# Graph message passing with gated edges and normalised node layers

A Trainium2 kernel in raw Bass, and a series of changes to it. Each change is traced through the code, then its result is given.

The kernel gathers node rows for each edge, forms messages and scatters their sums into node rows. `dense12` runs two matrix layers over `NB` blocks of 512 rows: each block is split into a high and a low part for three-product matmuls, and batch statistics come from VectorE. `dense3` adds the residual in four rotating PSUM buffers `pN`, applies two row normalisations through `u` and `o`, and stores the rows; `edges1` then treats the edge targets. Many buffers share bytes with `K.sums` through `same_place`. The engines run separate instruction streams, ordered by counting semaphores such as `product`, `lo_done`, `rs_done` and `o_done`.

## The inputs

The reference program's inputs, by name, type and shape:

~~~text
x: float32 [50000, 256]
src: int32 [12500]
dst: int32 [12500]
edge_attr_256: float32 [12500, 256]
edge_attr_256_n2: float32 [12500, 256]
edge_type_2: int32 [12500]
L0_gnn_W_pre: float32 [256, 256]
L0_gnn_b_pre: float32 [256]
L0_gnn_W1: float32 [256, 256]
L0_gnn_b1: float32 [256]
L0_gnn_g1: float32 [256]
L0_gnn_be1: float32 [256]
L0_gnn_W2: float32 [256, 256]
L0_gnn_b2: float32 [256]
L0_gnn_g2: float32 [256]
L0_gnn_be2: float32 [256]
L1_gnn_W_rel: float32 [2, 256, 256]
L1_gnn_b_rel: float32 [2, 256]
L1_gnn_W_ih: float32 [1024, 256]
L1_gnn_b_ih: float32 [1024]
L1_gnn_b_hh: float32 [1024]
L1_gnn_W1: float32 [128, 256]
L1_gnn_b1: float32 [128]
L1_gnn_W2: float32 [128, 128]
L1_gnn_b2: float32 [128]
L1_gnn_W3: float32 [256, 128]
L1_gnn_b3: float32 [256]
~~~

## The kernel

This version passes the check below. Parts that the changes do not touch are left out, as marked.

~~~python
from dataclasses import dataclass
from contextlib import ExitStack, contextmanager
import numpy as np
import concourse.bass as bass
from concourse import mybir
F32 = mybir.dt.float32
F32R = mybir.dt.float32r
I32 = mybir.dt.int32
U8 = mybir.dt.uint8
ALU = mybir.AluOpType
ACT = mybir.ActivationFunctionType
P = 128
F = 256
FP = 260
C = F // P
J = 4
HELD, KEPT = 4, 17
KEPT_WEIGHTS, KEPT_FREE, FREE_USED = 3, 2, 512
HELD_SUMS = 16
HOLD = HELD + HELD_SUMS
THIRD, THIRDS = 32, 2
B = J * P
EPS = 1e-5
NO_NODE = -5.0
REL, IH, M1, M2, M3, NBLK = 0, 8, 20, 22, 23, 25
GATES = 3
GATE_ROWS = (0, 2, 3)
COLS = 34
# ... lines 29 to 48 left out
def mm3(pe, out, lhs, rhs, first, last):
    pe.matmul(out, lhs[0], rhs[0], start=first, stop=False)
    pe.matmul(out, lhs[0], rhs[1], start=False, stop=False)
    return pe.matmul(out, lhs[1], rhs[0], start=False, stop=last)
@contextmanager
def stage_semaphores(nc):
# ... lines 55 to 57 left out
    nc.all_engine_barrier()
def wait(engine, semaphore, value):
    if not (isinstance(value, int) and value <= 0):
        engine.wait_ge(semaphore, value)
def halves(i):
    return ((2 * i, 0), (2 * i + 1, 1))
def quarters(i):
    return tuple((4 * i + q, q) for q in range(4))
def batch_steps(engine, n, step, ahead):
    loops = (n - ahead) // 4
    for k in range(-4, 4):
# ... lines 69 to 74 left out
def batch_of(n):
    return lambda k: not isinstance(k, int) or 0 <= k < n
def w3(w):
    return w[:, M3:M3 + C].rearrange("p b o -> p (b o)")
# ... lines 79 to 90 left out
def edges0(nc, A, K, S, c, used, block):
    def sb(name, shape, dt=F32):
        return c.enter_context(nc.sbuf_tensor(name, shape, dt))
    def sem(name):
        used.append(nc.alloc_semaphore(name))
        return used[-1]
# ... lines 97 to 139 left out
    EB = S.EB
    SIDE = 6
    @block.sync
    def _(sp):
        def load_attr(k):
            if k >= 4:
                sp.wait_ge(lo_done, k - 3)
            sp.dma_start(attr[:, k % 4], A["attr_t"][k]).then_inc(attr_full[k % 4], 16)
        def load_bases(k):
# ... lines 149 to 192 left out
    def _(pool):
        bound = pool.to_reg(S.N - 1)
        def gather(k):
            if k >= 3:
                pool.wait_ge(turned, k - 2)
            for j in range(J):
                t = k * J + j
                pool.indirect_dma_start(
                    out=edge[:, k % 3, j], out_offset=None, in_=A["x"],
                    in_offset=bass.IndirectOffsetOnAxis(ap=K.src[:, t:t + 1], axis=0),
                    bounds_check=bound, oob_is_err=False).then_inc(edge_full[k % 3], 16)
        pool.memset(K.ident[:], 0.0).then_inc(zeroed, 1)
        pool.wait_ge(zeroed, 1)
        pool.affine_select(out=K.ident[:], in_=K.ident[:], compare_op=ALU.not_equal, fill=1.0, base=0,
                           pattern=[[-1, P]], channel_multiplier=1).then_inc(consts, 1)
        pool.wait_ge(src_full, 16)
        for k in range(3):
            gather(k)
        pool.iota(slot[:], pattern=[[P, S.TC]], base=S.N, channel_multiplier=1).then_inc(consts, 1)
        pool.iota(end_i[:], pattern=[[0, 1]], base=B, channel_multiplier=B).then_inc(consts, 1)
        pool.iota(begin_i[:], pattern=[[B, S.NB]], base=0, channel_multiplier=0).then_inc(consts, 1)
        pool.iota(K.part_i[:], pattern=[[0, 1]], base=0, channel_multiplier=1).then_inc(consts, 1)
        pool.memset(K.minus_half[:], -0.5).then_inc(consts, 1)
        for k in range(3, EB):
            gather(k)
    @block.tensor
    def _(pe):
        def turn(k):
            pe.wait_ge(edge_full[k % 3], 64 * (k // 3 + 1))
            if k >= 2:
                pe.wait_ge(added, k - 1)
            for cc in range(C):
                for j in range(J):
                    last = pe.transpose(pT[k % 2][:, cc, j * P:(j + 1) * P], edge[:, k % 3, j, cc * P:(cc + 1) * P],
                                        K.ident[:])
            last.then_inc(turned, 1)
# ... lines 229 to 335 left out
    def _(dve):
# ... lines 337 to 351 left out
        def message(k):
            dve.wait_ge(bases_full[k % 3], 16 * (k // 3 + 1))
            dve.wait_ge(gelu_done, k + 1)
            dve.tensor_tensor(out=msg[:, k % 3], in0=msg[:, k % 3], in1=bases[:, k % 3], op=ALU.mult).then_inc(msg_done, 1)
        def sums(k):
            dve.wait_ge(msg_done, k + 1)
            if k == 0:
# ... lines 359 to 366 left out
        def base_row():
            then(dve.memset(hid4[:], 0.0))
            dve.wait_ge(gates_on, 3)
            dve.tensor_tensor(out=cell[:], in0=gate[:, 0], in1=gate[:, 1], op=ALU.mult).then_inc(cell_done, 1)
            dve.wait_ge(gates_on, 4)
            then(dve.tensor_tensor(out=hid[:], in0=gate[:, 2], in1=cell_t[:], op=ALU.mult))
            dve.tensor_copy(hid4[:], hid[:].rearrange("p (c o) -> p c o", o=1).to_broadcast([P, C, 4])).then_inc(side_ready, 1)
        def first_mlp():
            dve.tensor_scalar(out=a1[:], in0=pS[:, 0, 0:4], scalar1=K.m_b[:, 0:1], scalar2=0.0,
                              op0=ALU.add, op1=ALU.max).then_inc(side_ready, 1)
        def second_mlp():
            dve.tensor_scalar(out=a2[:], in0=pS[:, 0, 0:1].to_broadcast([P, P]), scalar1=K.m_b[:, 1:2], scalar2=0.0,
                              op0=ALU.add, op1=ALU.max).then_inc(side_ready, 1)
        def third_mlp():
            then(dve.tensor_tensor(out=K.base[:], in0=pS[:, 0], in1=b3[:], op=ALU.add))
# ... lines 382 to 395 left out
        def message_biases():
# ... lines 397 to 399 left out
            then(dve.tensor_tensor(out=K.msg_b[:], in0=through[:, 0, :, 0], in1=K.rel_b[:, 0:C], op=ALU.add))
            dve.tensor_tensor(out=K.msg_db[:], in0=second_bias[:], in1=K.msg_b[:], op=ALU.subtract).then_inc(side_ready, 1)
        dve.wait_ge(run_full, 32)
        dve.tensor_tensor(out=run[:], in0=run_i[:], in1=before_i[:], op=ALU.is_equal).then_inc(run_done, 1)
        dve.wait_ge(w0_full, 16)
        dve.tensor_copy(K.w0_h[:], raw_w0).then_inc(w0_split, 1)
        dve.wait_ge(w0_split, 1)
        dve.tensor_tensor(out=K.w0_l[:], in0=raw_w0, in1=K.w0_h[:].bitcast(F32), op=ALU.subtract).then_inc(w0_split, 1)
        dve.wait_ge(w0_split, 2)
        add(0)
# ... lines 410 to 413 left out
        dve.tensor_tensor(out=K.gate_b[:], in0=K.cols[:, 0:GATES * C], in1=K.cols[:, GATES * C:2 * GATES * C],
                          op=ALU.add).then_inc(biases, 1)
        dve.wait_ge(index_full, 64)
        dve.wait_ge(rel_i_full, 16)
# ... lines 418 to 453 left out
def node_rows(t, S):
    full = t[0:(S.NB - 1) * B, :].rearrange("(n p j) f -> n p (j f)", p=P, j=J)
    def at(k):
        if isinstance(k, int) and k == S.NB - 1:
            return t[S.last_node:S.N, :].rearrange("(p j) f -> p (j f)", j=J)
# ... lines 459 to 464 left out
def bn_coefficients(sem, sb, K, which, stats, coef, name):
    mv, var, rstd, tmp = (sb(f"{name}_mv", [P, C, 2]), sb(f"{name}_var", [P, C]), sb(f"{name}_rstd", [P, C]),
                          sb(f"{name}_tmp", [P, 2, C]))
    part, third = sb(f"{name}_part", [P, THIRDS, C, 2]), sem(f"{name}_third")
    step, var_ready, rstd_ready, ready = (sem(f"{name}_step"), sem(f"{name}_var_ready"), sem(f"{name}_rstd_ready"),
                                          sem(f"{name}_ready"))
    b, g, be = (K.bn[:, 3 * which + n] for n in range(3))
    def on_vector_part(dve, n):
        for cc in range(C):
            last = dve.bn_aggr(part[:, n, cc], stats[:, cc, n * THIRD:(n + 1) * THIRD].rearrange("p n s -> p (n s)"))
        last.then_inc(third, 1)
        dve.wait_ge(third, n + 1)
        if n == THIRDS - 1:
            for m in range(THIRDS):
                to = stats[:, :, THIRDS * THIRD - 1, 3 * m:3 * m + 3]
                dve.memset(to[:, :, 0:1], float(THIRD * B))
                dve.tensor_copy(to[:, :, 1:2], part[:, m, :, 0:1])
                last = dve.tensor_scalar(out=to[:, :, 2:3], in0=part[:, m, :, 1:2], scalar1=float(THIRD * B), scalar2=None, op0=ALU.mult)
            last.then_inc(third, 1)
    def on_vector(dve):
        dve.wait_ge(third, THIRDS + 1)
        for cc in range(C):
            last = dve.bn_aggr(mv[:, cc], stats[:, cc, THIRDS * THIRD - 1:].rearrange("p n s -> p (n s)"))
        last.then_inc(step, 1)
        dve.wait_ge(step, 1)
        dve.tensor_scalar(out=var[:], in0=mv[:, :, 1], scalar1=EPS, scalar2=None, op0=ALU.add).then_inc(var_ready, 1)
        dve.tensor_tensor(out=tmp[:, 0], in0=mv[:, :, 0], in1=b, op=ALU.add).then_inc(step, 1)
        dve.wait_ge(step, 2)
        dve.tensor_tensor(out=tmp[:, 1], in0=b, in1=tmp[:, 0], op=ALU.subtract)
        dve.wait_ge(rstd_ready, 1)
        dve.tensor_tensor(out=coef[:, 0], in0=g, in1=rstd[:], op=ALU.mult).then_inc(step, 1)
        dve.wait_ge(step, 3)
        dve.tensor_tensor(out=tmp[:, 0], in0=tmp[:, 1], in1=coef[:, 0], op=ALU.mult).then_inc(step, 1)
        dve.wait_ge(step, 4)
        dve.tensor_tensor(out=coef[:, 1], in0=tmp[:, 0], in1=be, op=ALU.add).then_inc(ready, 1)
    def on_pool(pool):
        pool.wait_ge(var_ready, 1)
        pool.tensor_tensor(out=rstd[:], in0=var[:], in1=K.minus_half[:, 0:C], op=ALU.pow).then_inc(rstd_ready, 1)
    return ready, on_vector_part, on_vector, on_pool
# ... lines 504 to 526 left out
def dense12(nc, A, K, S, c, used, block, first):
    def sb(name, shape, dt=F32):
        return c.enter_context(nc.sbuf_tensor("d_" + name, shape, dt))
    def sem(name):
        used.append(nc.alloc_semaphore("d_" + name))
        return used[-1]
    NB, ET = S.NB, S.ET
    early = ET * 3 // 4
    assert HELD_SUMS * J <= early
    passes = [(1, k) for k in range(NB)] + [(2, (NB - HOLD + n) % NB) for n in range(NB)]
    loads = [g for g, (layer, k) in enumerate(passes) if layer == 1 or k < NB - HOLD]
    stores = [g for g, (layer, k) in enumerate(passes) if (g < 2 * NB - KEPT if layer == 2 else k < NB - HOLD)]
    load_no, store_no = {g: n for n, g in enumerate(loads)}, {g: n for n, g in enumerate(stores)}
    ring = K.ring
    part_h, part_l, h, held, r, _ = K.shared_second
    pT, pH = K.pT, (K.pU, K.pS.rearrange("p j f -> p (j f)").rearrange("p (c e) -> p c e", c=C))
    halved_in = [sem(f"halved_in{n}") for n in range(4)]
    halved, row_read = sem("halved"), sem("row_read")
    full, stored = K.ring_full, [sem(f"stored{n}") for n in range(4)]
    turned, relu_done, hi_done, lo_done, product, stats_done, h_done = (
        sem("turned"), sem("relu"), sem("hi"), sem("lo"), sem("product"), sem("stats"), sem("h_done"))
    hi2_scalar, hi2_vector = sem("hi2_scalar"), sem("hi2_vector")
    coef = sb("coef", [P, 2, C])
    coef_ready, coef_part, coef_vector, coef_pool = bn_coefficients(sem, sb, K, 0, K.stats, coef, "bn1")
    coef2_ready, coef2_part, coef2_vector, coef2_pool = bn_coefficients(sem, sb, K, 1, K.stats2, K.coef2, "bn2")
    def layer2(g):
        return g >= NB
    def hi_on_scalar(g):
        return g % 3 == 0
    def bank(g):
        return (*pH, *pT)[(g - NB) % 4] if layer2(g) else pH[g % 2]
    def held_place(n):
        if n < HELD:
            return held[:, n]
        return K.sums[:, (n - HELD) * J:(n - HELD + 1) * J].rearrange("p j f -> p (j f)")
    def source(g):
        k = passes[g][1]
        return held_place(k - (NB - HOLD)) if k >= NB - HOLD else ring[:, load_no[g] % 4]
    def kept_at(n):
        raw_wl, free = K.shared_sums[5].rearrange("p b o -> p (b o)"), K.shared_sums[6][:, FREE_USED:]
        for space, size in ((held, HELD), (K.shared_sums[0], 4), (raw_wl, KEPT_WEIGHTS), (free, KEPT_FREE)):
            if n < size:
# ... lines 569 to 579 left out
    def _(sp):
        rows = node_rows(A["y"], S)
        def load(n):
            g = loads[n]
            layer, k = passes[g]
            if n < 4:
                sp.wait_ge(first.turned, S.EB)
            elif layer2(loads[n - 4]):
                sp.wait_ge(relu_done, loads[n - 4] - NB + 1)
            else:
                sp.wait_ge(turned, loads[n - 4] + 1)
            if layer == 2:
                sp.wait_ge(stored[k % 4], 16 * (k // 4 + 1))
                got = A["h1"][k]
            else:
                if k == S.late_block:
                    sp.wait_ge(K.copied, 16 * S.EB)
                needed = sp.value_load(K.need[0:1, k:k + 1], min_val=1, max_val=ET)
                sp.wait_ge(K.landed, needed)
                got = rows(k)
            sp.dma_start(ring[:, n % 4], got).then_inc(full[n % 4], 16)
        def store(n):
            g = stores[n]
            layer, k = passes[g]
            sp.wait_ge(h_done, g + 1)
            sp.dma_start(A["h2" if layer == 2 else "h1"][k], h[:, n % 4]).then_inc(stored[n % 4], 16)
        for n in range(4):
            load(n)
        for g in range(2 * NB + 3):
            if g in load_no and load_no[g] + 4 < len(loads):
                load(load_no[g] + 4)
            if g - 3 in store_no:
                store(store_no[g - 3])
    @block.gpsimd
    def _(pool):
        bound = pool.to_reg(S.N - 1)
        def take_back(t):
            pool.wait_ge(halved, t // J + 1)
            passed = pool.value_load(K.passed[0:1, t:t + 1], min_val=1, max_val=NB)
            pool.wait_ge(turned, passed)
            pool.sem_inc(row_read, 1)
            if t >= 4:
                pool.wait_ge(halved_in[t % 4], 16 * (t // 4))
            scatter_tile(pool, A, K, t, halved_in, bound)
        pool.wait_ge(first.need_done, 1)
        for t in range(ET + 4):
            if t >= 4:
                pool.wait_ge(K.added[t % 4], 16 * (t // 4))
                pool.sem_inc(K.landed, 1)
            if t < ET:
                pool.wait_ge(first.kept, t // J + 1)
                scatter_one(pool, A, K, S, t, K.added, bound)
        for t in range(early):
            take_back(t)
        coef_pool(pool)
        for t in range(early, ET):
            take_back(t)
        for q in range(4):
            pool.wait_ge(halved_in[q], 16 * ((ET - 1 - q) // 4 + 1))
    @block.tensor
    def _(pe):
        def turn(g):
            pe.wait_ge(full[g % 4], 16 * (g // 4 + 1))
            pe.wait_ge(*((lo_done, g - 1) if g >= 2 else (first.added, S.EB)))
            for cc in range(C):
                for j in range(J):
                    at = j * F + cc * P
                    last = pe.transpose(pT[g % 2][:, cc, j * P:(j + 1) * P], ring[:, g % 4, at:at + P], K.ident[:])
            last.then_inc(turned, 1)
        def multiply(g):
            w = 2 if layer2(g) else 1
            pe.wait_ge(lo_done, g + 1)
            if g < 2:
                pe.wait_ge(first.kept, S.EB)
            elif g < NB + 2:
                pe.wait_ge(h_done, g - 1)
            elif g >= NB + 4:
                pe.wait_ge(h_done, g - 3)
            for oc in range(C):
                for ic in range(C):
                    cols = slice(oc * P, (oc + 1) * P)
                    last = mm3(pe, bank(g)[:, oc], (K.w0_h[:, w, ic, cols], K.w0_l[:, w, ic, cols]),
                               (part_h[:, g % 2, ic], part_l[:, g % 2, ic]), ic == 0, ic == C - 1)
            last.then_inc(product, 1)
        turn(0)
        for g in range(2 * NB):
            if not layer2(g + 1):
                turn(g + 1)
            multiply(g)
    @block.scalar
    def _(act):
        for n in range(S.first_pieces + 5, S.EB):
            copy_piece(act, A, K, S, n)
        def hi(g):
            act.wait_ge(turned, g + 1)
            act.wait_ge(*((product, g - 1) if g >= 2 else (first.lo_done, S.EB)))
            act.activation(part_h[:, g % 2], pT[g % 2][:], ACT.Copy).then_inc(hi_done, 1)
        def relu(g):
            if g in load_no:
                act.wait_ge(full[load_no[g] % 4], 16 * (load_no[g] // 4 + 1))
            if g >= NB + 2:
                act.wait_ge(lo_done, g - 1)
            for cc in range(C):
                last = act.activation(r[:, g % 2, cc], source(g)[:, cc * B:(cc + 1) * B], ACT.Relu,
                                      bias=coef[:, 1, cc:cc + 1], scale=coef[:, 0, cc:cc + 1])
            last.then_inc(relu_done, 1)
        def hi2(g):
            if hi_on_scalar(g):
                act.wait_ge(relu_done, g - NB + 1)
                act.wait_ge(product, g - 1)
                act.activation(part_h[:, g % 2], r[:, g % 2], ACT.Copy).then_inc(hi2_scalar, 1)
        def out(g):
            act.wait_ge(stats_done, g + 1)
            if g in store_no and store_no[g] >= 4:
                act.wait_ge(stored[store_no[g] % 4], 16 * (store_no[g] // 4))
            free = passes[g][1] - (NB - HOLD) - HELD
            if not layer2(g) and free >= 0:
                for q in range(4):
                    act.wait_ge(halved_in[q], 16 * (free + 1))
            ringed = g - (2 * NB - 4)
            if ringed >= 0:
                act.wait_ge(stored[(len(stores) + ringed) % 4], 16 * ((len(stores) + ringed) // 4))
            if g == 2 * NB - KEPT + HELD:
                for q in range(4):
                    act.wait_ge(halved_in[q], 16 * ((ET - 1 - q) // 4 + 1))
            act.activation(target(g).rearrange("p (c n) -> p c n", c=C), bank(g)[:], ACT.Copy).then_inc(h_done, 1)
        def halve(n):
            act.wait_ge(K.landed, min((n + 1) * J, ET))
            piece = K.sums[:, n * J:(n + 1) * J]
            act.activation(piece, piece, ACT.Copy, scale=-0.5).then_inc(halved, 1)
        hi(0)
        hi(1)
        for g in range(1, NB + 1):
            if g + 1 < NB:
                hi(g + 1)
            out(g - 1)
            if g >= 8 and g % 3 == 2 and (g - 8) // 3 < S.EB:
                halve((g - 8) // 3)
        act.wait_ge(coef_ready, 1)
        for g in range(NB, NB + 2):
            relu(g)
            hi2(g)
        relu(NB + 2)
        for g in range(NB + 1, 2 * NB + 2):
            if g + 1 < 2 * NB:
                hi2(g + 1)
            if g >= NB + 2:
                out(g - 2)
            if g + 2 < 2 * NB:
                relu(g + 2)
    @block.vector
    def _(dve):
        def lo(g):
            dve.wait_ge(hi_done, g + 1)
            dve.tensor_tensor(out=part_l[:, g % 2], in0=pT[g % 2][:], in1=part_h[:, g % 2].bitcast(F32),
                              op=ALU.subtract).then_inc(lo_done, 1)
        def parts(g):
            on_scalar = sum(hi_on_scalar(n) for n in range(NB, g + 1))
            if hi_on_scalar(g):
                dve.wait_ge(hi2_scalar, on_scalar)
            else:
                dve.wait_ge(relu_done, g - NB + 1)
                dve.wait_ge(product, g - 1)
                dve.tensor_copy(part_h[:, g % 2], r[:, g % 2]).then_inc(hi2_vector, 1)
                dve.wait_ge(hi2_vector, g + 1 - NB - on_scalar)
            dve.tensor_tensor(out=part_l[:, g % 2], in0=r[:, g % 2], in1=part_h[:, g % 2].bitcast(F32),
                              op=ALU.subtract).then_inc(lo_done, 1)
        def stats(g):
            k, kept = passes[g][1], K.stats2 if layer2(g) else K.stats
            dve.wait_ge(product, g + 1)
            for cc in range(C):
                last = bn_stats_of(dve, kept[:, cc, k], bank(g)[:, cc], k == NB - 1, S)
            last.then_inc(stats_done, 1)
# ... lines 753 to 777 left out
def dense3(nc, A, K, S, c, used, block, second):
    def sb(name, shape, dt=F32):
        return c.enter_context(nc.sbuf_tensor(name, shape, dt))
    def sem(name):
        used.append(nc.alloc_semaphore(name))
        return used[-1]
    NB = S.NB
# ... lines 785 to 791 left out
    assert 320 + 2 * 4 * J <= FREE_USED
    h2_full, y_full, o_out = ([sem(f"d3_{name}{n}") for n in range(4)] for name in ("h2_full", "y_full", "o_out"))
    wl_full, wl_split, twice_done, pads_clear = sem("d3_wl_full"), sem("d3_wl_split"), sem("d3_twice"), sem("d3_pads")
    relu_done, summed, st1_done, u_done, st2_done, o_done = (
        sem("d3_relu"), sem("d3_summed"), sem("d3_st1"), sem("d3_u_done"), sem("d3_st2"), sem("d3_o_done"))
    v_done, rs_done, nb_done, root_kept = sem("d3_v_done"), sem("d3_rs_done"), sem("d3_nb_done"), sem("d3_root")
    def real(k):
        return 0 <= k < NB
    def batches(n):
        return n + 4
    @block.sync
    def _(sp):
        rows, out_rows = node_rows(A["y"], S), node_rows(A["out"], S)
        def load(k):
            if k >= KEPT:
                sp.wait_ge(relu_done, k - 3)
                sp.dma_start(h2[:, k % 4], A["h2"][order[k]]).then_inc(h2_full[k % 4], 16)
            if k >= 4:
                sp.wait_ge(summed, k - 3)
            sp.dma_start(y[:, k % 4], rows(order[k])).then_inc(y_full[k % 4], 16)
        def store(k):
            sp.wait_ge(o_done, k + 1)
            sp.wait_ge(root_kept, k + 1)
            some = slice(S.dup if order[k] == NB - 1 else 0, P)
            sp.dma_start(out_rows(order[k])[some], o[some, k % 4].rearrange("p j f -> p (j f)")).then_inc(o_out[k % 4], 16)
        for q in range(4):
            sp.wait_ge(second.halved_in[q], 16 * ((S.ET - 1 - q) // 4 + 1))
        for k in range(4):
            load(k)
        for q in range(4):
            sp.wait_ge(second.stored[q], 16 * ((second.stores - 1 - q) // 4 + 1))
        for k in range(NB + 3):
            if k + 4 < NB:
                load(k + 4)
            if k == NB // 2:
                sp.dma_start(raw_wl[:], A["wt"]).then_inc(wl_full, 16)
            if k >= 3:
                store(k - 3)
        for q in range(4):
            sp.wait_ge(o_out[q], 16 * ((NB - 1 - q) // 4 + 1))
    @block.tensor
    def _(pe):
        pe.wait_ge(twice_done, 1)
        for k in range(NB):
            pe.wait_ge(y_full[k % 4], 16 * (k // 4 + 1))
            if k >= 4:
                pe.wait_ge(u_done, k - 3)
            else:
                pe.wait_ge(second.h_done, 2 * NB - (3, 2, 0, 0)[k])
            for two in range(J // 2):
                pe.matmul(pN[k % 4][:, 2 * two:2 * two + 2].rearrange("p j f -> p (j f)"), twice[:],
                          y[:, k % 4, two * 2 * F:(two + 1) * 2 * F], start=True, stop=False)
            pe.wait_ge(relu_done, k + 1)
            for j in range(J):
                for cc in range(C):
                    last = pe.matmul(pN[k % 4][:, j, cc * P:(cc + 1) * P], r[:, k % 4, cc, j * P:(j + 1) * P], K.ident[:],
                                     start=False, stop=j % 2 == 1 and cc == C - 1)
            last.then_inc(summed, 1)
    @block.scalar
    def _(act):
        def relu(k):
            if k >= KEPT:
                act.wait_ge(h2_full[k % 4], 16 * ((k - KEPT) // 4 + 1))
            else:
                act.wait_ge(second.h_done, 2 * NB - KEPT + k + 1)
            if k >= 4:
                act.wait_ge(summed, k - 3)
            block_k = second.kept_at(k) if k < KEPT else h2[:, k % 4]
            for cc in range(C):
                last = act.activation(r[:, k % 4, cc], block_k[:, cc * B:(cc + 1) * B], ACT.Relu,
                                      bias=K.coef2[:, 1, cc:cc + 1], scale=K.coef2[:, 0, cc:cc + 1])
            last.then_inc(relu_done, 1)
        def normed(k):
            n = (k - 1) % 4
            act.wait_ge(nb_done, k + 1)
            act.wait_ge(u_done, k + 1)
            if k >= 4:
                act.wait_ge(o_out[k % 4], 16 * (k // 4))
            for j in range(J):
                last = act.activation(o[:, k % 4, j, 0:F], u[:, k % 3, j], ACT.Identity, bias=nb[:, n, j:j + 1],
                                      scale=rs[:, n, J + j:J + j + 1])
            last.then_inc(o_done, 1)
        act.wait_ge(second.coef_ready, 1)
        for k in range(6):
            relu(k)
        for k in range(NB):
            normed(k)
            if k + 6 < NB:
                relu(k + 6)
    @block.gpsimd
    def _(pool):
        pool.tensor_scalar(out=twice[:], in0=K.ident[:], scalar1=2.0, scalar2=None, op0=ALU.mult).then_inc(twice_done, 1)
        second.coef_pool(pool)
        pool.memset(o[:, :, :, F:FP], 0.0).then_inc(pads_clear, 1)
        pool.wait_ge(pads_clear, 1)
        for n in range(-3, NB - 1):
            a, b, at = n + 3, n + 1, n % 4
            now = slice(0 if real(a) else J, 2 * J if real(b) else J)
            if real(a):
                pool.wait_ge(st1_done, a + 1)
            if real(b):
                pool.wait_ge(st2_done, b + 1)
            if n >= 1:
                pool.wait_ge(u_done, n)
            if n >= 3:
                pool.wait_ge(o_done, n - 2)
            pool.tensor_scalar(out=v[:, at, now], in0=st[:, at, now, 2], scalar1=1.0 / F, scalar2=EPS,
                               op0=ALU.mult, op1=ALU.add).then_inc(v_done, 1)
            if real(b):
                pool.tensor_scalar(out=nm[:, at], in0=st[:, at, J:2 * J, 1], scalar1=-1.0, scalar2=None, op0=ALU.mult)
            pool.wait_ge(v_done, batches(n))
            pool.tensor_tensor(out=rs[:, at, now], in0=v[:, at, now], in1=K.minus_half[:, now], op=ALU.pow).then_inc(rs_done, 1)
            pool.wait_ge(rs_done, batches(n))
            if real(b):
                pool.tensor_tensor(out=nb[:, at], in0=nm[:, at], in1=rs[:, at, J:2 * J], op=ALU.mult).then_inc(nb_done, 1)
                if b >= 4:
                    pool.wait_ge(o_out[b % 4], 16 * (b // 4))
                pool.tensor_tensor(out=o[:, b % 4, :, F], in0=v[:, at, J:2 * J], in1=rs[:, at, J:2 * J],
                                   op=ALU.mult).then_inc(root_kept, 1)
    @block.vector
    def _(dve):
        def pairs(out, rows):
            for p in range(J // 2):
                last = dve.bn_stats(out[:, 2 * p:2 * p + 2].rearrange("p j s -> p (j s)"),
                                    rows[:, 2 * p:2 * p + 2].rearrange("p j f -> p f j"))
            return last
        def first(k):
            dve.wait_ge(summed, k + 1)
            if k >= 4:
                dve.wait_ge(rs_done, batches(k - 7))
            pairs(st[:, (k - 3) % 4, 0:J], pN[k % 4]).then_inc(st1_done, 1)
        def second(k):
            dve.wait_ge(rs_done, batches(k - 3))
            if k >= 3:
                dve.wait_ge(o_done, k - 2)
            for j in range(J):
                last = dve.scalar_tensor_tensor(out=u[:, k % 3, j], in0=pN[k % 4][:, j], scalar=rs[:, (k - 3) % 4, j:j + 1],
                                                in1=K.base[:], op0=ALU.mult, op1=ALU.add)
            last.then_inc(u_done, 1)
            dve.wait_ge(u_done, k + 1)
            pairs(st[:, (k - 1) % 4, J:2 * J], u[:, k % 3]).then_inc(st2_done, 1)
        for k in range(-3, NB - 1):
            if real(k + 3):
                first(k + 3)
            if real(k + 1):
                second(k + 1)
        dve.wait_ge(root_kept, NB)
        dve.wait_ge(wl_full, 16)
        dve.tensor_copy(K.wl_h[:], raw_wl[:]).then_inc(wl_split, 1)
        dve.wait_ge(wl_split, 1)
        dve.tensor_tensor(out=K.wl_l[:], in0=raw_wl[:], in1=K.wl_h[:].bitcast(F32), op=ALU.subtract)
def edges1(nc, A, K, S):
    with ExitStack() as c:
        used = c.enter_context(stage_semaphores(nc))
        def sb(name, shape, dt=F32):
            return c.enter_context(nc.sbuf_tensor(name, shape, dt))
        def sem(name):
            used.append(nc.alloc_semaphore("e1_" + name))
            return used[-1]
        def part(name, shape):
            return sb(name + "_h", shape, F32R), sb(name + "_l", shape, F32R)
        EB = S.EB
        HELD = 8
# ... lines 955 to 971 left out
        pX = c.enter_context(nc.psum_tensor("pX", [P, C, B], F32))
        pR = c.enter_context(nc.psum_tensor("pR", [P, C, B], F32))
        pG = c.enter_context(nc.psum_tensor("pG", [P, C, B], F32))
        pM = c.enter_context(nc.psum_tensor("pM", [P, C * B], F32))
# ... lines 976 to 994 left out
        def real(k):
            return 0 <= k < EB
# ... lines 997 to 1008 left out
        def _(sp):
            def load_has(k):
                if k >= 4:
                    sp.wait_ge(hid_done, C * 2 * (k - 3))
                    sp.wait_ge(summed, C * (k - 3))
                one = A["has_u8"][:, k * B:(k + 1) * B].rearrange("(a r) e -> a r e", a=1)
                sp.dma_start(has[:, k % 4], one.to_broadcast([P, 2, B])).then_inc(has_full[k % 4], 16)
                line = A["cont"][k * B:k * B + tiles(k) * P].rearrange("(a e) -> a e", a=1)
                sp.dma_start(cont[:, k % 4, wide(k)], line.to_broadcast([P, tiles(k) * P])).then_inc(cont_full[k % 4], 16)
            def source_rows(k):
                return A["x_src"][k * B:k * B + tiles(k) * P, :].rearrange("(j p) f -> p j f", p=P)
            def move_out(k):
                sp.wait_ge(picked[k % 2], 64 * (k // 2 - 2) + 16 * tiles(k))
                sp.dma_start(source_rows(k), bounce[:, k % 2, 0:tiles(k)]).then_inc(moved_out[k % 2], 16)
            def load_src(k):
                sp.wait_ge(moved_out[k % 2], 16 * (k // 2 - 1))
                sp.wait_ge(turned, k - 3)
                sp.dma_start(xs[:, k % 4, 0:tiles(k)], source_rows(k)).then_inc(xs_full[k % 4], 16)
            load_has(0)
            load_has(1)
            load_has(2)
            for k in range(-2, EB):
                if k >= 1 and k + 3 < EB:
                    load_src(k + 3)
                if k >= 0 and k + 3 < EB:
                    load_has(k + 3)
                for n in picks(k):
                    move_out(n)
        @block.gpsimd
        def _(pool):
# ... lines 1039 to 1064 left out
            def deviations(k):
# ... lines 1066 to 1070 left out
                pool.tensor_scalar(out=v[:, some], in0=st[:, some, 2], scalar1=1.0 / F, scalar2=EPS,
                                   op0=ALU.mult, op1=ALU.add).then_inc(v_done, 1)
                pool.wait_ge(v_done, k + 1)
                pool.tensor_tensor(out=rs[:, some], in0=v[:, some], in1=K.minus_half[:, some], op=ALU.pow).then_inc(rs_done, 1)
                pool.wait_ge(rs_done, k + 1)
                pool.tensor_tensor(out=nb[:, some], in0=nm[:, some], in1=rs[:, some], op=ALU.mult).then_inc(nb_done, 1)
            def store(k):
                pool.wait_ge(o_done, k + 1)
                for j in range(tiles(k)):
                    t = k * J + j
                    pool.indirect_dma_start(
                        out=A["out"], out_offset=bass.IndirectOffsetOnAxis(ap=K.target[:, t:t + 1], axis=0),
                        in_=o[:, k % HELD, j], in_offset=None, bounds_check=last_node,
                        oob_is_err=False).then_inc(o_out[k % HELD], 16)
            fetch_src(0)
            fetch_src(1)
# ... lines 1087 to 1118 left out
            def turn(k):
                pe.wait_ge(scaled, k + 1)
                if k >= 1:
                    pe.wait_ge(xt_lo, k)
                for cc in range(C):
                    for j in range(tiles(k)):
                        last = pe.transpose(pX[:, cc, j * P:(j + 1) * P], xs[:, k % 4, j, cc * P:(cc + 1) * P], K.ident[:])
                last.then_inc(turned, 1)
# ... lines 1127 to 1203 left out
        def _(act):
# ... lines 1205 to 1257 left out
            for k in range(-2, EB + 1):
# ... lines 1259 to 1270 left out
                if real(k):
# ... lines 1272 to 1277 left out
                    if k >= 1:
                        act.wait_ge(m1_done, k)
                    act.activation(hnp[0][:, :, wide(k)], hn[:, :, wide(k)], ACT.Copy).then_inc(hn_hi, 1)
                if real(k - 1):
                    normed(k - 1)
# ... lines 1283 to 1287 left out
        def _(dve):
            def low(parts, whole, k, hi_done, lo_done, count):
                at = (..., wide(k))
                dve.wait_ge(hi_done, count)
                dve.tensor_tensor(out=parts[1][at], in0=whole[at], in1=parts[0][at].bitcast(F32),
                                  op=ALU.subtract).then_inc(lo_done, 1)
            def hidden(k, r, oc):
                dve.wait_ge(has_full[k % 4], 16 * (k // 4 + 1))
                dve.wait_ge(rel_done, C * (2 * k + r) + oc + 1)
                dve.scalar_tensor_tensor(out=hid[r][:, oc, wide(k)], in0=pR[:, oc, wide(k)], scalar=K.minus_rel_b[:, r * C + oc:r * C + oc + 1],
                                         in1=has[:, k % 4, r, wide(k)], op0=ALU.max, op1=ALU.mult).then_inc(hid_done, 1)
            def add_bias(k, cc):
                dve.wait_ge(m_done, C * k + cc + 1)
# ... lines 1301 to 1303 left out
                dve.scalar_tensor_tensor(out=msg[:, k % 2, cc, wide(k)], in0=has[:, k % 4, 1, wide(k)], scalar=K.msg_db[:, cc:cc + 1],
                                         in1=pL[:, cc, wide(k)], op0=ALU.mult, op1=ALU.add).then_inc(biased, 1)
            def sums(k, cc):
                dve.wait_ge(cont_full[k % 4], 16 * (k // 4 + 1))
                dve.wait_ge(msg_done, C * k + cc + 1)
# ... lines 1309 to 1311 left out
                dve.tensor_tensor_scan(msg[:, k % 2, cc, wide(k)], cont[:, k % 4, wide(k)], msg[:, k % 2, cc, wide(k)], start,
                                       ALU.mult, ALU.add).then_inc(summed, 1)
            def sum_lo(k, cc):
                dve.wait_ge(agg_hi, C * k + cc + 1)
                dve.tensor_tensor(out=aggp[1][:, cc, wide(k)], in0=msg[:, k % 2, cc, wide(k)],
                                  in1=aggp[0][:, cc, wide(k)].bitcast(F32), op=ALU.subtract).then_inc(agg_lo, 1)
            for k in range(-2, EB + 1):
                if real(k):
# ... lines 1320 to 1351 left out
                if real(k - 1):
# ... lines 1353 to 1362 left out
                    if k >= 2:
                        dve.wait_ge(nb_done, k - 1)
                    some = slice(0, tiles(k - 1))
                    dve.tensor_tensor(out=u[:, some], in0=xd[:, (k - 1) % 2, some, 0:F], in1=pY[:, some],
                                      op=ALU.add).then_inc(u_done, 1)
                    dve.wait_ge(u_done, k)
                    for p in range(tiles(k - 1) // 2):
# ... lines 1370 to 1372 left out
                if real(k):
# ... lines 1374 to 1376 left out
                    dve.tensor_tensor(out=cell[:, :, wide(k)], in0=gate[0][:, :, wide(k)], in1=gate[1][:, :, wide(k)],
                                      op=ALU.mult).then_inc(cell_done, 1)
                if real(k + 2):
                    low(xt, pX, k + 2, xt_hi, xt_lo, k + 3)
                if real(k):
                    dve.wait_ge(gate_on, C * (GATES * k + GATES))
                    dve.wait_ge(cell_on, k + 1)
                    dve.tensor_tensor(out=hn[:, :, wide(k)], in0=gate[2][:, :, wide(k)], in1=cell_t[:, :, wide(k)],
                                      op=ALU.mult).then_inc(hn_done, 1)
                    low(hnp, hn, k, hn_hi, hn_lo, k + 1)
                if real(k + 1):
                    add_bias(k + 1, 0)
                    add_bias(k + 1, 1)
class Persistent:
    def __init__(self, nc, c, S):
        def sb(name, shape, dt=F32):
            return c.enter_context(nc.sbuf_tensor("k_" + name, shape, dt))
# ... lines 1394 to 1411 left out
        self.copied = c.enter_context(nc.semaphore("copied"))
        self.added = [c.enter_context(nc.semaphore(f"added{n}")) for n in range(4)]
        self.landed, self.rows_copied = c.enter_context(nc.semaphore("landed")), c.enter_context(nc.semaphore("rows_copied"))
        self.ring_full = [c.enter_context(nc.semaphore(f"ring_full{n}")) for n in range(4)]
        self.copies = sb("copies", [1, S.early_tiles], I32)
def build(nc, A, nodes, edges):
    S = Shapes(nodes, edges)
    for name, shape in (("y", (S.N, F)), ("x_src", (S.TC * P, FP)),
                        ("h1", (S.NB, P, C * B)), ("h2", (S.NB, P, C * B))):
        A[name] = nc.dram_tensor(f"scratch_{name}", shape, F32, kind="Internal").ap()
    A["cont"] = nc.dram_tensor("scratch_cont", (S.TC * P,), U8, kind="Internal").ap()
    A["has_u8"] = nc.dram_tensor("scratch_has_u8", (2, S.TC * P), U8, kind="Internal").ap()
    A["need"] = nc.dram_tensor("scratch_need", (S.NB,), I32, kind="Internal").ap()
    A["passed"] = nc.dram_tensor("scratch_passed", (S.ET,), I32, kind="Internal").ap()
    with ExitStack() as c:
        def sb(name, shape, dt=F32):
            return nc.sbuf_tensor("k_" + name, shape, dt)
        K = Persistent(nc, c, S)
        with ExitStack() as place:
            bases, cont = (place.enter_context(nc.sbuf_tensor(name, shape, dt, side="right")) for name, shape, dt in (
                ("bases", [P, 3, C, B], F32), ("cont", [P, S.TC * P], U8)))
        with ExitStack() as place:
            held, stats = (place.enter_context(nc.sbuf_tensor(name, shape, F32, side="right")) for name, shape in (
                ("d_held", [P, HELD, C * B]), ("stats", [P, C, S.NB, 6])))
        K.wl_h, K.wl_l = (c.enter_context(nc.sbuf_tensor(name, [P, NBLK, P], F32R, side="right")) for name in ("k_wl_h", "k_wl_l"))
        with ExitStack() as inner:
            def room(name, shape):
                return inner.enter_context(sb(name, shape))
            used = inner.enter_context(stage_semaphores(nc))
            def same_place(space, *groups):
                made = []
                for group in groups:
                    with ExitStack() as place:
                        made.append([place.enter_context(space(name, shape, dt)) for name, shape, dt in group])
                        if group is groups[-1]:
                            inner.enter_context(place.pop_all())
                return made
            (K.sums,), K.shared_sums = same_place(
                nc.sbuf_tensor, (("sums", [P, S.TC, F], F32),),
                (("d3_h2", [P, 4, C * B], F32), ("d3_y", [P, 4, J * F], F32), ("d3_r", [P, 4, C, B], F32),
                 ("d3_u", [P, 3, J, F], F32), ("d3_o", [P, 4, J, FP], F32), ("d3_raw_wl", [P, NBLK, P], F32),
                 ("d3_free", [P, S.TC * F - 4 * (3 * C * B + J * F // 4 * 3 + J * FP) - NBLK * P], F32)))
            K.ring = room("ring", [P, 4, J * F])
            (attr, msg, e_l, e_h, small), (part_h, part_l, h, r, stats2) = same_place(
                nc.sbuf_tensor,
                (("attr", [P, 4, C, B], F32), ("msg", [P, 3, C, B], F32), ("e_l", [P, C, B], F32R), ("e_h", [P, C, B], F32R),
# ... lines 1458 to 1474 left out
def laid_out(i):
    E = i["src"].shape[0]
    S = Shapes(i["x"].shape[0], E)
# ... lines 1478 to 1510 left out
def kernel(**inputs):
# ... lines 1512 to 1515 left out
    for name, value in laid_out({n: np.asarray(v) for n, v in inputs.items()}).items():
        a = np.ascontiguousarray(value)
        arrays[f"in_{name}"] = a
        A[name] = nc.dram_tensor(f"in_{name}", a.shape, mybir.dt.from_np(a.dtype), kind="ExternalInput").ap()
    nodes, edges = inputs["x"].shape[0], inputs["src"].shape[0]
    A["out"] = nc.dram_tensor("out_0", (nodes, FP), F32, kind="ExternalOutput").ap()
# ... lines 1522 to 1524 left out
~~~

## The check

Each version is built for the chip and then run in the instruction-level simulator with its race detector on. The run must end, and the outputs must be finite and agree with the reference within bounds. A version can fail by a data race (a PSUM bank conflict among them), a semaphore race, a deadlock, NaN or inf, wrong values, a read of memory that it has not written, or a refusal by the build. The simulator fills memory that was never written with NaN and refuses most reads of bytes that still belong to an earlier tile.

## Change 1, to the kernel above

~~~diff
--- before.py
+++ after.py
@@ -795,6 +795,7 @@
     relu_done, summed, st1_done, u_done, st2_done, o_done = (
         sem("d3_relu"), sem("d3_summed"), sem("d3_st1"), sem("d3_u_done"), sem("d3_st2"), sem("d3_o_done"))
     v_done, rs_done, nb_done, root_kept = sem("d3_v_done"), sem("d3_rs_done"), sem("d3_nb_done"), sem("d3_root")
+    last_scaled, last_moved, last_normed = sem("d3_last_scaled"), sem("d3_last_moved"), sem("d3_last_normed")
     def real(k):
         return 0 <= k < NB
     def batches(n):
@@ -811,6 +812,7 @@
             sp.dma_start(y[:, k % 4], rows(order[k])).then_inc(y_full[k % 4], 16)
         def store(k):
             sp.wait_ge(o_done, k + 1)
+            sp.wait_ge(last_normed, k + 1)
             sp.wait_ge(root_kept, k + 1)
             some = slice(S.dup if order[k] == NB - 1 else 0, P)
             sp.dma_start(out_rows(order[k])[some], o[some, k % 4].rearrange("p j f -> p (j f)")).then_inc(o_out[k % 4], 16)
@@ -867,14 +869,24 @@
             act.wait_ge(u_done, k + 1)
             if k >= 4:
                 act.wait_ge(o_out[k % 4], 16 * (k // 4))
-            for j in range(J):
+            for j in range(J - 1):
                 last = act.activation(o[:, k % 4, j, 0:F], u[:, k % 3, j], ACT.Identity, bias=nb[:, n, j:j + 1],
                                       scale=rs[:, n, J + j:J + j + 1])
             last.then_inc(o_done, 1)
+        def scale_last(k):
+            act.wait_ge(rs_done, batches(k - 3))
+            if k >= 3:
+                act.wait_ge(last_normed, k - 2)
+            act.activation(u[:, k % 3, J - 1], pN[k % 4][:, J - 1], ACT.Identity,
+                           scale=rs[:, (k - 3) % 4, J - 1:J]).then_inc(last_scaled, 1)
         act.wait_ge(second.coef_ready, 1)
         for k in range(6):
             relu(k)
+        scale_last(0)
+        scale_last(1)
         for k in range(NB):
+            if k + 2 < NB:
+                scale_last(k + 2)
             normed(k)
             if k + 6 < NB:
                 relu(k + 6)
@@ -884,6 +896,17 @@
         second.coef_pool(pool)
         pool.memset(o[:, :, :, F:FP], 0.0).then_inc(pads_clear, 1)
         pool.wait_ge(pads_clear, 1)
+        def move_last(k):
+            pool.wait_ge(last_scaled, k + 1)
+            pool.tensor_tensor(out=u[:, k % 3, J - 1], in0=u[:, k % 3, J - 1], in1=K.base[:], op=ALU.add).then_inc(last_moved, 1)
+        def norm_last(k):
+            n = (k - 1) % 4
+            pool.wait_ge(nb_done, k + 1)
+            pool.wait_ge(last_moved, k + 1)
+            if k >= 4:
+                pool.wait_ge(o_out[k % 4], 16 * (k // 4))
+            pool.tensor_scalar(out=o[:, k % 4, J - 1, 0:F], in0=u[:, k % 3, J - 1], scalar1=rs[:, n, 2 * J - 1:2 * J],
+                               scalar2=nb[:, n, J - 1:J], op0=ALU.mult, op1=ALU.add).then_inc(last_normed, 1)
         for n in range(-3, NB - 1):
             a, b, at = n + 3, n + 1, n % 4
             now = slice(0 if real(a) else J, 2 * J if real(b) else J)
@@ -908,28 +931,39 @@
                     pool.wait_ge(o_out[b % 4], 16 * (b // 4))
                 pool.tensor_tensor(out=o[:, b % 4, :, F], in0=v[:, at, J:2 * J], in1=rs[:, at, J:2 * J],
                                    op=ALU.mult).then_inc(root_kept, 1)
+            if real(n + 2):
+                move_last(n + 2)
+            if real(n):
+                norm_last(n)
+        norm_last(NB - 1)
     @block.vector
     def _(dve):
-        def pairs(out, rows):
-            for p in range(J // 2):
-                last = dve.bn_stats(out[:, 2 * p:2 * p + 2].rearrange("p j s -> p (j s)"),
-                                    rows[:, 2 * p:2 * p + 2].rearrange("p j f -> p f j"))
-            return last
+        def pair(out, rows, p):
+            return dve.bn_stats(out[:, 2 * p:2 * p + 2].rearrange("p j s -> p (j s)"),
+                                rows[:, 2 * p:2 * p + 2].rearrange("p j f -> p f j"))
         def first(k):
             dve.wait_ge(summed, k + 1)
             if k >= 4:
                 dve.wait_ge(rs_done, batches(k - 7))
-            pairs(st[:, (k - 3) % 4, 0:J], pN[k % 4]).then_inc(st1_done, 1)
+            for p in range(J // 2):
+                last = pair(st[:, (k - 3) % 4, 0:J], pN[k % 4], p)
+            last.then_inc(st1_done, 1)
         def second(k):
             dve.wait_ge(rs_done, batches(k - 3))
             if k >= 3:
                 dve.wait_ge(o_done, k - 2)
-            for j in range(J):
+            for j in range(J - 1):
+                if j == J // 2:
+                    dve.wait_ge(last_scaled, k + 1)
                 last = dve.scalar_tensor_tensor(out=u[:, k % 3, j], in0=pN[k % 4][:, j], scalar=rs[:, (k - 3) % 4, j:j + 1],
                                                 in1=K.base[:], op0=ALU.mult, op1=ALU.add)
             last.then_inc(u_done, 1)
             dve.wait_ge(u_done, k + 1)
-            pairs(st[:, (k - 1) % 4, J:2 * J], u[:, k % 3]).then_inc(st2_done, 1)
+            for p in range(J // 2):
+                if p == J // 2 - 1:
+                    dve.wait_ge(last_moved, k + 1)
+                last = pair(st[:, (k - 1) % 4, J:2 * J], u[:, k % 3], p)
+            last.then_inc(st2_done, 1)
         for k in range(-3, NB - 1):
             if real(k + 3):
                 first(k + 3)
~~~

The last row group, `J - 1`, of `u` and `o` in `dense3` moves from VectorE and ScalarE to a ScalarE scaling and two GpSimd steps, ordered by `last_scaled`, `last_moved` and `last_normed`. Two things are to be checked: whether ScalarE and VectorE never read one PSUM bank of `pN` at once, and whether the waits among `scale_last`, `move_last`, `norm_last` and `second` form no cycle.

TensorE fills `pN[k % 4]` with two outputs of 512 fp32, one 2 KiB bank each, so row groups 2 and 3 share a bank. `first(k)` reads both banks and posts `st1_done`; GpSimd awaits it before `rs_done` reaches `k + 1`, which `scale_last(k)` awaits before reading group 3. VectorE in `second(k)` reads groups 0 and 1 from the other bank, then waits `last_scaled` at `k + 1` before group 2. The refill waits `u_done`, posted by that group 2 instruction. Every pair of accesses to one bank is ordered, as the PSUM page of the Trainium skill demands even for reads.

`scale_last(k)` needs `rs_done` `k + 1` and `last_normed` `k - 2`, both from GpSimd trip `n` = `k - 3`. `move_last(k)` runs in trip `k - 2`. `second(k)` then posts `st2_done`, wanted by trip `k - 1`. `norm_last(k)`, in trip `k` or, for the last block, after the loop, uses `nb_done` from trip `k - 1`. ScalarE reaches `scale_last(k)` after `normed(k - 3)`, which needs `nb_done` from trip `k - 4`. Each wait points to an earlier trip, so no circle closes.

Verdict: it passes the check.

Result: the version passed the check.

## Change 2, to the kernel above

This one passes the check and is taken as given; a later change starts from it.

~~~diff
--- before.py
+++ after.py
@@ -17,6 +17,7 @@
 HELD, KEPT = 4, 17
 KEPT_WEIGHTS, KEPT_FREE, FREE_USED = 3, 2, 512
 HELD_SUMS = 16
+POOL_FROM = 20
 HOLD = HELD + HELD_SUMS
 THIRD, THIRDS = 32, 2
 B = J * P
@@ -539,26 +540,40 @@
     load_no, store_no = {g: n for n, g in enumerate(loads)}, {g: n for n, g in enumerate(stores)}
     ring = K.ring
     part_h, part_l, h, held, r, _ = K.shared_second
+    third_h, third_l = K.shared_parts
     pT, pH = K.pT, (K.pU, K.pS.rearrange("p j f -> p (j f)").rearrange("p (c e) -> p c e", c=C))
     halved_in = [sem(f"halved_in{n}") for n in range(4)]
     halved, row_read = sem("halved"), sem("row_read")
     full, stored = K.ring_full, [sem(f"stored{n}") for n in range(4)]
     turned, relu_done, hi_done, lo_done, product, stats_done, h_done = (
         sem("turned"), sem("relu"), sem("hi"), sem("lo"), sem("product"), sem("stats"), sem("h_done"))
-    hi2_scalar, hi2_vector = sem("hi2_scalar"), sem("hi2_vector")
+    hi2_scalar, hi2_vector, hi2_pool = sem("hi2_scalar"), sem("hi2_vector"), sem("hi2_pool")
     coef = sb("coef", [P, 2, C])
     coef_ready, coef_part, coef_vector, coef_pool = bn_coefficients(sem, sb, K, 0, K.stats, coef, "bn1")
     coef2_ready, coef2_part, coef2_vector, coef2_pool = bn_coefficients(sem, sb, K, 1, K.stats2, K.coef2, "bn2")
     def layer2(g):
         return g >= NB
     def hi_on_scalar(g):
-        return g % 3 == 0
+        return g % 3 == 0 and g < NB + POOL_FROM
+    def hi_on_pool(g):
+        return g >= NB + POOL_FROM
     def bank(g):
         return (*pH, *pT)[(g - NB) % 4] if layer2(g) else pH[g % 2]
     def held_place(n):
         if n < HELD:
             return held[:, n]
         return K.sums[:, (n - HELD) * J:(n - HELD + 1) * J].rearrange("p j f -> p (j f)")
+    def parts_of(g):
+        at = (g - NB) % 3 if layer2(g) else g % 2
+        return (part_h[:, at], part_l[:, at]) if at < 2 else (third_h[:], third_l[:])
+    def wait_part(engine, g):
+        if g >= NB + 3:
+            engine.wait_ge(product, g - 2)
+        elif g == NB + 2:
+            for q in range(4):
+                engine.wait_ge(halved_in[q], 16 * (HELD_SUMS + 2))
+        else:
+            engine.wait_ge(product, g - 1)
     def source(g):
         k = passes[g][1]
         return held_place(k - (NB - HOLD)) if k >= NB - HOLD else ring[:, load_no[g] % 4]
@@ -634,6 +649,11 @@
         coef_pool(pool)
         for t in range(early, ET):
             take_back(t)
+        for g in range(NB, 2 * NB):
+            if hi_on_pool(g):
+                pool.wait_ge(relu_done, g - NB + 1)
+                wait_part(pool, g)
+                pool.tensor_copy(parts_of(g)[0], r[:, g % 2]).then_inc(hi2_pool, 1)
         for q in range(4):
             pool.wait_ge(halved_in[q], 16 * ((ET - 1 - q) // 4 + 1))
     @block.tensor
@@ -655,11 +675,12 @@
                 pe.wait_ge(h_done, g - 1)
             elif g >= NB + 4:
                 pe.wait_ge(h_done, g - 3)
+            high, low = parts_of(g)
             for oc in range(C):
                 for ic in range(C):
                     cols = slice(oc * P, (oc + 1) * P)
                     last = mm3(pe, bank(g)[:, oc], (K.w0_h[:, w, ic, cols], K.w0_l[:, w, ic, cols]),
-                               (part_h[:, g % 2, ic], part_l[:, g % 2, ic]), ic == 0, ic == C - 1)
+                               (high[:, ic], low[:, ic]), ic == 0, ic == C - 1)
             last.then_inc(product, 1)
         turn(0)
         for g in range(2 * NB):
@@ -686,8 +707,8 @@
         def hi2(g):
             if hi_on_scalar(g):
                 act.wait_ge(relu_done, g - NB + 1)
-                act.wait_ge(product, g - 1)
-                act.activation(part_h[:, g % 2], r[:, g % 2], ACT.Copy).then_inc(hi2_scalar, 1)
+                wait_part(act, g)
+                act.activation(parts_of(g)[0], r[:, g % 2], ACT.Copy).then_inc(hi2_scalar, 1)
         def out(g):
             act.wait_ge(stats_done, g + 1)
             if g in store_no and store_no[g] >= 4:
@@ -723,10 +744,10 @@
         for g in range(NB + 1, 2 * NB + 2):
             if g + 1 < 2 * NB:
                 hi2(g + 1)
+            if g + 2 < 2 * NB:
+                relu(g + 2)
             if g >= NB + 2:
                 out(g - 2)
-            if g + 2 < 2 * NB:
-                relu(g + 2)
     @block.vector
     def _(dve):
         def lo(g):
@@ -735,15 +756,18 @@
                               op=ALU.subtract).then_inc(lo_done, 1)
         def parts(g):
             on_scalar = sum(hi_on_scalar(n) for n in range(NB, g + 1))
+            on_pool = sum(hi_on_pool(n) for n in range(NB, g + 1))
             if hi_on_scalar(g):
                 dve.wait_ge(hi2_scalar, on_scalar)
+            elif hi_on_pool(g):
+                dve.wait_ge(hi2_pool, on_pool)
             else:
                 dve.wait_ge(relu_done, g - NB + 1)
-                dve.wait_ge(product, g - 1)
-                dve.tensor_copy(part_h[:, g % 2], r[:, g % 2]).then_inc(hi2_vector, 1)
-                dve.wait_ge(hi2_vector, g + 1 - NB - on_scalar)
-            dve.tensor_tensor(out=part_l[:, g % 2], in0=r[:, g % 2], in1=part_h[:, g % 2].bitcast(F32),
-                              op=ALU.subtract).then_inc(lo_done, 1)
+                wait_part(dve, g)
+                dve.tensor_copy(parts_of(g)[0], r[:, g % 2]).then_inc(hi2_vector, 1)
+                dve.wait_ge(hi2_vector, g + 1 - NB - on_scalar - on_pool)
+            high, low = parts_of(g)
+            dve.tensor_tensor(out=low, in0=r[:, g % 2], in1=high.bitcast(F32), op=ALU.subtract).then_inc(lo_done, 1)
         def stats(g):
             k, kept = passes[g][1], K.stats2 if layer2(g) else K.stats
             dve.wait_ge(product, g + 1)
@@ -1446,8 +1470,9 @@
                         if group is groups[-1]:
                             inner.enter_context(place.pop_all())
                 return made
-            (K.sums,), K.shared_sums = same_place(
+            (K.sums,), (_, *K.shared_parts), K.shared_sums = same_place(
                 nc.sbuf_tensor, (("sums", [P, S.TC, F], F32),),
+                (("d_ahead", [P, HELD_SUMS * J * F], F32), ("d_third_h", [P, C, B], F32R), ("d_third_l", [P, C, B], F32R)),
                 (("d3_h2", [P, 4, C * B], F32), ("d3_y", [P, 4, J * F], F32), ("d3_r", [P, 4, C, B], F32),
                  ("d3_u", [P, 3, J, F], F32), ("d3_o", [P, 4, J, FP], F32), ("d3_raw_wl", [P, NBLK, P], F32),
                  ("d3_free", [P, S.TC * F - 4 * (3 * C * B + J * F // 4 * 3 + J * FP) - NBLK * P], F32)))
~~~

## Change 3, on top of change 2

This one passes the check and is taken as given; a later change starts from it.

~~~diff
--- before.py
+++ after.py
@@ -533,7 +533,7 @@
         return used[-1]
     NB, ET = S.NB, S.ET
     early = ET * 3 // 4
-    assert HELD_SUMS * J <= early
+    assert (HELD_SUMS + 2) * J <= early
     passes = [(1, k) for k in range(NB)] + [(2, (NB - HOLD + n) % NB) for n in range(NB)]
     loads = [g for g, (layer, k) in enumerate(passes) if layer == 1 or k < NB - HOLD]
     stores = [g for g, (layer, k) in enumerate(passes) if (g < 2 * NB - KEPT if layer == 2 else k < NB - HOLD)]
~~~

## Change 4, on top of change 1

~~~diff
--- before.py
+++ after.py
@@ -838,6 +838,7 @@
             pe.wait_ge(y_full[k % 4], 16 * (k // 4 + 1))
             if k >= 4:
                 pe.wait_ge(u_done, k - 3)
+                pe.wait_ge(last_scaled, k - 3)
             else:
                 pe.wait_ge(second.h_done, 2 * NB - (3, 2, 0, 0)[k])
             for two in range(J // 2):
@@ -953,8 +954,6 @@
             if k >= 3:
                 dve.wait_ge(o_done, k - 2)
             for j in range(J - 1):
-                if j == J // 2:
-                    dve.wait_ge(last_scaled, k + 1)
                 last = dve.scalar_tensor_tensor(out=u[:, k % 3, j], in0=pN[k % 4][:, j], scalar=rs[:, (k - 3) % 4, j:j + 1],
                                                 in1=K.base[:], op0=ALU.mult, op1=ALU.add)
             last.then_inc(u_done, 1)
~~~

VectorE's wait on `last_scaled` before row group `J // 2` in `second` is removed, and TensorE gains a wait on `last_scaled` before it refills `pN[k % 4]`. Two things are to be checked: whether ScalarE's read of `pN` in `scale_last` stays apart from VectorE's reads of the same bank, and whether `rs` is still reused only after `scale_last` has read it.

TensorE writes `pN[k % 4][:, 2 * two:2 * two + 2]` as one output of 512 fp32, a full 2 KiB bank, so row groups 2 and 3 lie in one bank. `scale_last(k)` has ScalarE read group `J - 1` = 3 once `rs_done` reaches `k + 1`. `second(k)` has VectorE wait for the same count, `batches(k - 3)` = `k + 1`, and then read groups 0, 1 and 2. At block 0 one increment of `rs_done` releases both engines, so the reads of groups 2 and 3 are unordered. `last_moved` is awaited only after VectorE's three reads, and TensorE's new wait holds back the refill, neither reader. The PSUM page of the Trainium skill states that two engines reading one bank and quadrant collide, even at different bytes, and that the data can come back wrong.

`rs` slot `(k - 3) % 4` is next written in GpSimd trip `k + 1`. Trip `k - 2` ran `move_last(k)`, which waited `last_scaled` at `k + 1`, so that reuse is ordered. The bank reads are what breaks.

Verdict: it fails with a data race.

Result: the version failed with a data race.

~~~text
PsumBankConflict: PSUM bank conflict (core 0): DVE READ(d3_pN0) and the earlier Activation READ(d3_pN0) both use PSUM bank 1, partitions 0-31, and nothing orders them: the earlier instruction is Activation instruction #690 and engine DVE is only synchronized with Activation instructions through #683. Two engines may not access one 2048-byte PSUM bank within the same 32-partition quadrant at the same time, reads included and whether or not their bytes overlap (here partitions 0-127 on Activation and 0-127 on DVE): the bank is one single-ported RAM per partition and the hardware does not arbitrate. On trn2 the NEFF runs to completion and NRT reports TRAINIUM_NC_ERROR_TYPE_PSUM_COLLISION (NRT_EXEC_COMPLETED_WITH_ERR, code 1004), a colliding read can return corrupted data and a colliding Activation or DVE write is mostly dropped; measured for every pairing of a PE write, an Activation read or write and a DVE read or write in one block, clean across quadrants and across banks. Order the two with a semaphore wait, or put them on different banks. (neuron-cc's scheduler fences such pairs, in a pass concourse does not run; Tile serializes the accesses to each PSUM bank.)
[cut]
~~~

## Change 5, to the kernel above

~~~diff
--- before.py
+++ after.py
@@ -867,7 +867,7 @@
             act.wait_ge(u_done, k + 1)
             if k >= 4:
                 act.wait_ge(o_out[k % 4], 16 * (k // 4))
-            for j in range(J):
+            for j in range(J - 1):
                 last = act.activation(o[:, k % 4, j, 0:F], u[:, k % 3, j], ACT.Identity, bias=nb[:, n, j:j + 1],
                                       scale=rs[:, n, J + j:J + j + 1])
             last.then_inc(o_done, 1)
~~~

The loop in `normed` now runs over `J - 1` row groups instead of `J`, and nothing else is altered. Two things are to be checked: whether `o_done` still implies that every part of `u[:, k % 3]` has been read before its reuse, and whether every element of `o[:, k % 4]` that `store` sends has been written for that block.

`normed(k)` posts `o_done` on its last activation, now row group 2. Group 3 of `u[:, k % 3]` is read by VectorE's `pairs`. Those statistics post `st2_done`, which GpSimd awaits before it posts `nb_done`, and `normed(k)` waits `nb_done` at `k + 1`. `second(k + 3)` waits `o_done` at `k + 1` before it rewrites the slot, so every read of `u` is over by then and this place holds.

`store(k)` sends `o[some, k % 4]`, all four groups of `FP` = 260 columns. In `dense3`, `pool.memset(o[:, :, :, F:FP], 0.0)` fills columns 256 to 259, the `root_kept` step rewrites column 256, and `normed` fills columns 0 to 255 of groups 0, 1 and 2. Columns 0 to 255 of group 3, 1 KiB on each partition, have no writer. `d3_o` lies in the place of `sums`, so `store(0)` reads bytes that still belong to that earlier tensor, and the simulator refuses the read. On a chip those rows of `out` would receive leftover bytes.

Verdict: it reads memory that it has not written, or goes out of bounds.

Result: the version read memory that it had not written, or went out of bounds.

~~~text
RuntimeError: Attempt to read data for sbuf tensor d3_o (id: 38) accessed memory that's potentially conflicting with
  - sums (line 1445, 
~~~

## Change 6, on top of change 1

~~~diff
--- before.py
+++ after.py
@@ -838,6 +838,7 @@
             pe.wait_ge(y_full[k % 4], 16 * (k // 4 + 1))
             if k >= 4:
                 pe.wait_ge(u_done, k - 3)
+                pe.wait_ge(last_scaled, k - 3)
             else:
                 pe.wait_ge(second.h_done, 2 * NB - (3, 2, 0, 0)[k])
             for two in range(J // 2):
@@ -869,7 +870,7 @@
             act.wait_ge(u_done, k + 1)
             if k >= 4:
                 act.wait_ge(o_out[k % 4], 16 * (k // 4))
-            for j in range(J - 1):
+            for j in range(J):
                 last = act.activation(o[:, k % 4, j, 0:F], u[:, k % 3, j], ACT.Identity, bias=nb[:, n, j:j + 1],
                                       scale=rs[:, n, J + j:J + j + 1])
             last.then_inc(o_done, 1)
~~~

The loop in `normed` covers all `J` row groups again while `norm_last` stays, and TensorE also waits on `last_scaled` before refilling `pN`. Two things are to be checked: whether accesses by ScalarE and GpSimd to `o[:, k % 4, J - 1, 0:F]` are ordered, and whether `u[:, k % 3, J - 1]` is final when `normed` reads it.

`normed(k)` on ScalarE now writes `o[:, k % 4, 3, 0:F]`, and `norm_last(k)` on GpSimd writes the same 256 columns. `normed(k)` waits `nb_done` and `u_done` at `k + 1`; `norm_last(k)` waits `nb_done` and `last_moved` at `k + 1`; from block 4 both wait the same `o_out` count. Neither waits for the other's count of block `k`. GpSimd's own `o_done` wait in trip `n`, present from trip 3, asks `n - 2` and so reaches `normed(n - 3)`, while that trip runs `norm_last(n)`. At block 0 the two writes are already unordered, a data race on `o`. TensorE's added wait concerns `pN` only.

`move_last(k)` posts `last_moved`, which VectorE awaits before its last pair statistics; these give `st2_done` and then `nb_done`. So `u[:, k % 3, J - 1]` is final when `normed(k)` reads it, and both writers apply the same `rs` and `nb`. `store(k)` waits for both counts, so a chip would send a valid row whichever write lands last; the detector's rule is what breaks.

Verdict: it fails with a data race.

Result: the version failed with a data race.

~~~text
RaceCondition: Single-core race (core 0)
WRITE(d3_o) without proper synchronization with prior op WRITE(d3_o) which is Activation instruction #696, but this WRITE is only synchronized with Activation instructions through #692.
Prior Instruction I-14603 : ACT Activation out=[dt.float32@d3_o_set+780:[[4160, 128], [1, 256]]] in=[dt.float32@d3_u_set+768:[[3072, 128], [1, 256]], dt.float32@d3_free_set+351:[[2880, 128], [1, 1]], dt.float32@d3_free_set+319:[[2880, 128], [1, 1]], 0] func=ActivationFunctionType.Identity  update:S[d3_o_done]++1
[cut]
~~~

## Change 7, on top of change 1

~~~diff
--- before.py
+++ after.py
@@ -812,7 +812,6 @@
             sp.dma_start(y[:, k % 4], rows(order[k])).then_inc(y_full[k % 4], 16)
         def store(k):
             sp.wait_ge(o_done, k + 1)
-            sp.wait_ge(last_normed, k + 1)
             sp.wait_ge(root_kept, k + 1)
             some = slice(S.dup if order[k] == NB - 1 else 0, P)
             sp.dma_start(out_rows(order[k])[some], o[some, k % 4].rearrange("p j f -> p (j f)")).then_inc(o_out[k % 4], 16)
@@ -838,6 +837,7 @@
             pe.wait_ge(y_full[k % 4], 16 * (k // 4 + 1))
             if k >= 4:
                 pe.wait_ge(u_done, k - 3)
+                pe.wait_ge(last_scaled, k - 3)
             else:
                 pe.wait_ge(second.h_done, 2 * NB - (3, 2, 0, 0)[k])
             for two in range(J // 2):
~~~

The wait on `last_normed` is taken out of `store`, and TensorE gains a wait on `last_scaled` before it refills `pN[k % 4]`. Two things are to be checked: whether the awaited count of `last_scaled` matches the block that last held that `pN` buffer, and whether `o_done` and `root_kept` imply that `norm_last` has written the rows that `store` sends.

`pN[k % 4]` last held block `k - 4`. TensorE's new wait asks `last_scaled` at `k - 3`, the count that `scale_last(k - 4)` posts, so it names the right block. `u_done` at `k - 3` already follows it, because `second(k - 4)` awaits that count before group 2. This place holds.

`store(0)` now waits `o_done` at 1 and `root_kept` at 1. `normed(0)` posts `o_done` after row groups 0 to 2. `root_kept` reaches 1 in GpSimd trip `n` = -1, where `b` is 0. `norm_last(0)`, the writer of columns 0 to 255 of group 3, comes in trip 0, behind `st1_done` 4, `st2_done` 2 and `move_last(2)`. On the sync queue `load(7)` precedes `store(0)` and needs `summed` 4, which `first(3)` itself awaits before it posts `st1_done` 4. So `store(0)` can be released while group 3 is unwritten. `d3_o` lies over `sums`, and the simulator refuses a read of bytes that still belong to it; a chip would send stale bytes.

Verdict: it reads memory that it has not written, or goes out of bounds.

Result: the version read memory that it had not written, or went out of bounds.

~~~text
RuntimeError: Attempt to read data for sbuf tensor d3_o (id: 38) accessed memory that's potentially conflicting with
  - sums (line 1479, 
~~~

## Change 8, on top of change 3

~~~diff
--- before.py
+++ after.py
@@ -680,7 +680,7 @@
                 for ic in range(C):
                     cols = slice(oc * P, (oc + 1) * P)
                     last = mm3(pe, bank(g)[:, oc], (K.w0_h[:, w, ic, cols], K.w0_l[:, w, ic, cols]),
-                               (high[:, ic], low[:, ic]), ic == 0, ic == C - 1)
+                               (part_h[:, g % 2, ic], part_l[:, g % 2, ic]), ic == 0, ic == C - 1)
             last.then_inc(product, 1)
         turn(0)
         for g in range(2 * NB):
@@ -707,8 +707,8 @@
         def hi2(g):
             if hi_on_scalar(g):
                 act.wait_ge(relu_done, g - NB + 1)
-                wait_part(act, g)
-                act.activation(parts_of(g)[0], r[:, g % 2], ACT.Copy).then_inc(hi2_scalar, 1)
+                act.wait_ge(product, g - 1)
+                act.activation(part_h[:, g % 2], r[:, g % 2], ACT.Copy).then_inc(hi2_scalar, 1)
         def out(g):
             act.wait_ge(stats_done, g + 1)
             if g in store_no and store_no[g] >= 4:
~~~

`multiply` and `hi2` go back to `part_h[:, g % 2]` and `part_l[:, g % 2]`, with `hi2` waiting on `product`, while `parts` and the GpSimd copy keep `parts_of(g)`. Two things are to be checked: whether writers and readers of each pass's high and low parts name the same buffer, and whether each part is overwritten only after the `multiply` that reads it.

In layer 2 `parts_of(g)` rotates three buffers by `(g - NB) % 3`, and `parts` and the GpSimd copy write there. `multiply` now reads `part_h[:, g % 2]` and `part_l[:, g % 2]`, chosen by parity. At pass `NB + 2` VectorE puts the low part in `third_l`, while TensorE reads `part_l[:, g % 2]`, which holds another pass. Writers and readers name different buffers; this second fault shows as wrong values only when outputs are compared.

Let `g` be `NB + 3`, or `NB + 4` if `NB + 3` is a multiple of 3, so that VectorE copies the high part. `at` is 0 or 1, and the copy goes to `part_h[:, at]`. Its `wait_part` asks `product` at `g - 2`, which covers the multiplies through pass `g - 3`. Passes `g - 2` and `g - 1` differ in parity, so one of their multiplies reads that same buffer. `relu_done` follows `lo_done`, which starts those multiplies and does not end them. No wait in `parts` puts the copy after TensorE's read of `part_h`, so the two race and the detector stops the run.

Verdict: it fails with a data race.

Result: the version failed with a data race.

~~~text
RaceCondition: Single-core race (core 0)
WRITE(d_part_h) without proper synchronization with prior op READ(d_part_h) which is PE instruction #2713, but this WRITE is only synchronized with PE instructions through #2694.
Prior Instruction I-8662 :  PE Matmult out=[dt.float32@pT0_set+512:[[1024, 128], [1, 512]]] in=[dt.float32r@d_part_h_set:[[2048, 128], [1, 512]], dt.float32r@k_w0_h_set+1152:[[1536, 128], [1, 128]]] start_tensor_calc=True stop_tensor_calc=False tile_size=(128, 128) tile_position=(0, 0) 
Current Instruction I-11899 : DVE TensorCopy wait:S[d_product]>=99 out=[dt.float32r@d_part_h_set:[[2048, 128], [1, 1024]]] in=[dt.float32@d_r_set+1024:[[2048, 128], [1, 1024]]]  update:S[d_hi2_vector]++1
~~~
